# A change to a kernel

A Trainium2 kernel in raw Bass. Each change is traced through the code before it is run; then its result is given, and at the end why.

## The inputs

The reference program's inputs, by name, type and shape:

~~~text
x: float32 [1250, 1024]
src: int32 [20000]
dst: int32 [20000]
L0_gnn_W: float32 [4, 1024, 256]
L0_gnn_a_l: float32 [4, 256]
L0_gnn_a_r: float32 [4, 256]
L0_ffn_rail_maker: float32 [4, 64, 16, 16]
L0_ffn_rail_up_proj: float32 [4, 64, 64, 16]
L0_ffn_w_cproj: float32 [1024, 16384]
L1_gnn_W: float32 [1024, 1024]
L1_gnn_b: float32 [1024]
L1_ffn_w1s: float32 [1024, 256]
L1_ffn_w2s: float32 [1024, 256]
L1_ffn_w3s: float32 [256, 1024]
L1_ffn_W1: float32 [8, 1024, 256]
L1_ffn_W2: float32 [8, 1024, 256]
L1_ffn_W3: float32 [8, 256, 1024]
L1_ffn_Wg: float32 [1024, 8]
~~~

## The kernel

This version passes the check below. Parts that the changes do not touch are left out, as marked.

~~~python
from contextlib import ExitStack
import concourse.bass as bass
from concourse import mybir
F32 = mybir.dt.float32
F32R = mybir.dt.float32r
F16 = mybir.dt.float16
I32 = mybir.dt.int32
U16 = mybir.dt.uint16
ALU = mybir.AluOpType
ACT = mybir.ActivationFunctionType
AX = mybir.AxisListType
NODES = 1250
DIM = 1024
EDGES = 20000
HEADS = 4
P = 125
TILES = NODES // P
# ... lines 18 to 21 left out
HEAD_F = DIM // HEADS
# ... lines 23 to 28 left out
EXPERTS = 8
INTER = 256
SLOT = 128
SLOTS = (NODES - EXPERTS) // SLOT + EXPERTS
EXTRAS = SLOTS - EXPERTS
SLOPE = 0.2
# ... lines 35 to 52 left out
def desk_places():
    a, b, z = NODES, NODES, TILES * (HEAD_F + 1)
    lent = 3 * a + b + 3 * z
    row_a = [0, a, 2 * a, lent + 3 * b]
    row_b = [3 * a] + [lent + k * b for k in range(3)]
    zh = [3 * a + b + k * z for k in range(3)] + [lent + 3 * b + a]
# ... lines 59 to 61 left out
    return {"row_a": row_a, "row_b": row_b, "zh": zh, "w": lent - 6 * DIM, "w_last": w_last, "xt": xt, "rows": rows,
            "z": rows + 2 * HEAD_F, "size": lent + 3 * b + a + z}
DESK = desk_places()
# ... lines 65 to 72 left out
    def sem(self, name):
        semaphore = self.nc.alloc_semaphore(f"{self.stage}_{name}")
        self.spent.append(semaphore)
        return semaphore
# ... lines 77 to 81 left out
    for half in range(2):
# ... lines 83 to 88 left out
def opening(nc, ident, room, counts, ct, cnt, deg, indeg, X_all, x, w, a_l, a_r, z_d, el, er, src, dst, maker, up, combs, scales, spare, eps, desk, xz_d, z_down):
# ... lines 90 to 92 left out
    with ExitStack() as ctx:
        c = Core(nc, ctx, "open")
        src_f, dst_f = [c.sb(n, [P, 2 * CHUNKS + GROUP], F32) for n in ("src_f", "dst_f")]
        early = room[:, 2 * (4096 + 4096 + 512 + 2048):2 * TILES * NODES].bitcast(F32)
# ... lines 97 to 99 left out
        iota_i = desk[0:P, GROUP * 625:GROUP * 625 + NODES].bitcast(I32)
        iota_h = desk[0:P, GROUP * 625 + NODES:GROUP * 625 + NODES + 625].bitcast(F16)
        zeros_h = c.sb("zeros_h", [P, P], F16)
        hot_dst = [desk[0:P, GROUP * 625 + NODES + 625 + k * 64:GROUP * 625 + NODES + 625 + (k + 1) * 64].bitcast(F16)[:, 0:P] for k in range(GROUP)]
# ... lines 104 to 108 left out
        begin, before = c.sb("begin", [TILES, 1], F32), c.sb("before", [TILES, TILES], F32)
        low, low1, high = c.sb("low", [TILES, 1], F32), c.sb("low1", [TILES, 1], F32), c.sb("high", [TILES, 1], F32)
# ... lines 111 to 118 left out
        xn = spare[1][0:P, DIM:2 * DIM]
        xt = [desk[:, DESK["xt"][k]:DESK["xt"][k] + KT * P].bitcast(F16).rearrange("p (n k f) -> p n k f", n=2, k=KT) for k in range(2)]
        xt_of = [{"hi": xt[k][:, 0], "lo": xt[k][:, 1]} for k in range(2)]
        parts = [(spare[0][:, k * DIM:(k + 1) * DIM] if k < 2 else wz[:, k - 2, :]).bitcast(F16) for k in range(KT)]
# ... lines 123 to 128 left out
        mixed = spare[1][0:P, 0:DIM].bitcast(mybir.dt.bfloat16).rearrange("p (s h f) -> p s h f", s=2, h=HEADS)
# ... lines 130 to 154 left out
        edges_in, weights_in, rows_in = c.sem("edges_in"), c.sem("weights_in"), c.sem("rows_in")
# ... lines 156 to 165 left out
        x_turned, z_sum, z_set = c.sem("x_turned"), c.sem("z_sum"), c.sem("z_set")
# ... lines 167 to 172 left out
        columns = [(0, BANK), (BANK, 2 * BANK), (2 * BANK, NODES)]
# ... lines 174 to 178 left out
        with nc.Block() as block:
            @block.sync
            def _(sp):
# ... lines 182 to 191 left out
                for n, row in enumerate((a_l, a_r)):
                    sp.dma_start(rows[:, n, :], row[0:EARLY_F].partition_broadcast(128)).then_inc(rows_in, 16)
                    sp.dma_start(rows_last[:, n, :], row[EARLY_F:DIM].partition_broadcast(128)).then_inc(rows_in, 16)
# ... lines 195 to 197 left out
                for lo, hi, room_of in ((0, 2, spare[0][:, 0:2 * DIM]), (2, KT, desk[:, DESK["w"]:DESK["w"] + 6 * DIM])):
                    sp.dma_start(desk[:, DESK["w_last"] + lo * HEAD_F:DESK["w_last"] + hi * HEAD_F].bitcast(F16).rearrange("p (k n f) -> p k n f", n=2, f=HEAD_F),
                                 room_of.bitcast(F16).rearrange("p (k n f) -> p k n f", n=2, f=DIM)[:, :, :, EARLY_F:DIM]).then_inc(w_packed, 16)
                for t in range(TILES):
# ... lines 202 to 205 left out
                    rows_to(sp, counts[t * P:(t + 1) * P, :], cnt[:, t, :], u_stored)
# ... lines 207 to 218 left out
            def _(pool):
# ... lines 220 to 228 left out
                nc.gpsimd.iota(iota_i[:], [[1, NODES]], base=0, channel_multiplier=0).then_inc(iotas, 1)
# ... lines 230 to 241 left out
                for t in range(TILES):
# ... lines 243 to 245 left out
                    nc.gpsimd.tensor_copy(cnt[:, t, :], count_f).then_inc(u_ready, 1)
# ... lines 247 to 250 left out
            def _(dve):
# ... lines 252 to 286 left out
                nc.vector.tensor_scalar(low[:], low1[:], -1.0, float(CHUNKS - 1), ALU.mult, ALU.add).then_inc(step, 1)
                dve.wait_ge(step, 6)
                nc.vector.scalar_tensor_tensor(last[:], low[:], float(GROUP + 1), high[:], ALU.add, ALU.max).then_inc(step, 1)
                dve.wait_ge(step, 7)
                nc.vector.tensor_tensor(span[:], last[:], low[:], ALU.subtract).then_inc(step, 1)
# ... lines 292 to 295 left out
                nc.vector.tensor_copy(bounds[:, 0:1], low[:])
# ... lines 297 to 371 left out
                def dots(t, half):
                    if t == 0:
                        dve.wait_ge(rows_in, 64)
# ... lines 375 to 377 left out
                    for h in HEADS_OF[half]:
                        f = slice(h * HEAD_F, (h + 1) * HEAD_F)
                        for side_of, to in enumerate((el, er)):
# ... lines 381 to 431 left out
            def _(pe):
# ... lines 433 to 442 left out
                def combine():
                    pe.wait_ge(spread_set, 2)
                    pe.wait_ge(f_ready, 1)
                    for o in range(OCTETS):
# ... lines 447 to 452 left out
                        for h in range(HEADS):
                            mm = nc.tensor.matmul(ps_comb[:, o % 3, h * 128:(h + 1) * 128],
                                                  mk[:, o * HEADS + h].rearrange("p r i -> p (r i)"),
                                                  upb[:, o * HEADS + h].rearrange("p b k -> p (b k)"), start=True, stop=True)
                        mm.then_inc(comb_sum, 1)
                def half_z(t, half):
# ... lines 459 to 465 left out
                    mm.then_inc(z_sum, 1)
                def first_z():
                    pe.wait_ge(xt_lo_set, 2)
                    for k in range(KT):
                        pe.wait_ge(w_lo_set, k + 1)
                        for half in range(2):
# ... lines 472 to 475 left out
                            if k == KT - 1:
                                mm.then_inc(z_sum, 1)
# ... lines 478 to 533 left out
            def _(act):
                def root(n, lo, hi):
                    act.wait_ge(stat_set, 2 * n + 2)
                    nc.scalar.activation(std[:, lo:hi], mean_var[:, lo:hi, 1], ACT.Sqrt, bias=eps_down[:],
# ... lines 538 to 547 left out
                def x_hi(n):
                    act.wait_ge(x_turned, n + 1)
                    if n >= 2:
                        act.wait_ge(z_sum, 2 * n - 2)
# ... lines 552 to 555 left out
                def z_copy(t, half):
                    act.wait_ge(z_sum, 2 * t + half + 1)
# ... lines 558 to 562 left out
                def count_turned(t):
                    act.wait_ge(turned, t + 1)
                    for j in range(TILES):
                        cp = nc.scalar.activation(ct[:, j, t * P:(t + 1) * P], ps_t[0:P, j // 4, (j % 4) * P:(j % 4 + 1) * P],
# ... lines 567 to 573 left out
                for b in range(2):
                    up_of = nc.scalar.activation(upb[:, :, b, :], up_c.rearrange("p o (h k) -> p (o h) k", h=HEADS), ACT.Copy,
                                                 scale=side[:, b:b + 1])
                up_of.then_inc(spread_set, 1)
                for r in range(8):
                    mk_of = nc.scalar.activation(mk[:, :, r, :], mk_c.rearrange("p o (h i) -> p (o h) i", h=HEADS), ACT.Copy,
# ... lines 580 to 583 left out
                for t in range(TILES):
# ... lines 585 to 588 left out
                    nc.scalar.activation(count_f, ps_count[:, 0:NODES], ACT.Copy, accum_out=indeg[:, t:t + 1]).then_inc(f_ready, 1)
                    if t == 0:
                        root(0, 0, 2)
                        for o in range(OCTETS):
                            if o == 2:
                                x_hi(0)
                            act.wait_ge(comb_sum, o + 1)
                            nc.scalar.copy(comb[:, o, :], ps_comb[:, o % 3, :]).then_inc(comb_set, 1)
                            if o == 0:
                                act.wait_ge(w_step, 4)
                            w_hi(o)
                            if o == 5:
                                x_hi(1)
                    elif t + 1 < TILES:
                        x_hi(t + 1)
                    if t == 0:
                        root(1, 2, 3)
                    if t == 1:
                        root(2, 3, LATE)
                    if t == 4:
                        root(3, LATE, TILES)
                    z_copy(t, 0)
                    if t == 0:
                        z_copy(t, 1)
                    count_turned(t)
                    if t >= 1:
                        z_copy(t, 1)
                    if t == 1:
                        act.wait_ge(scale_step, 3)
                        nc.scalar.activation(combs["hi"][:].rearrange("p o h f -> p (o h f)"), comb.rearrange("p o f -> p (o f)"),
                                             ACT.Copy, scale=up_scale[:, 0:1].bitcast(F32)).then_inc(hi_set, 1)
def attention(nc, X, ident, ct, cnt, z_d, el, er, deg, dis, stat_parts, spare, mean_var, std, rstd, rstd_up, eps, ps, rows_d, desk, xz_d, z_down):
    HALF_T = TILES // 2
    HALF = HALF_T * P
    ZW = HEAD_F + 1
    DEEP = 4
    TAKE_LAG = 3
    BANKS = 8
    with ExitStack() as ctx:
        c = Core(nc, ctx, "att")
        row_a = [desk[0:P, a:a + NODES] for a in DESK["row_a"]]
        row_b = [desk[0:P, a:a + NODES] for a in DESK["row_b"]]
        zh = [desk[0:P, a:a + TILES * ZW].rearrange("p (t f) -> p t f", f=ZW) for a in DESK["zh"]]
        w_last = desk[:, DESK["w_last"]:DESK["w_last"] + KT * HEAD_F].bitcast(F16).rearrange("p (k n f) -> p k n f", n=2, f=HEAD_F)
        rows_last = desk[0:P, DESK["rows"]:DESK["rows"] + 2 * HEAD_F].rearrange("p (s f) -> p s f", s=2)
        xt = [desk[:, DESK["xt"][k]:DESK["xt"][k] + KT * P] for k in (1, 0, 2, 3)]
        xt_of = [b.bitcast(F16).rearrange("p (n k f) -> p n k f", n=2, k=KT) for b in xt]
        z_last = [desk[0:P, DESK["z"] + k * HEAD_F:DESK["z"] + (k + 1) * HEAD_F] for k in range(2)]
        z_order = [TILES - 1, TILES - 2] + list(range(TILES - 2))
        xt_in = [c.sem(f"xt_in{k}") for k in range(4)]
        z_sum, z_set, z_dots, z_stored = c.sem("z_sum"), c.sem("z_set"), c.sem("z_dots"), [c.sem(f"z_stored{k}") for k in range(2)]
        max_el, top, peak = [c.sb(n, [P, TILES, HEADS], F32) for n in ("max_el", "top", "peak")]
        el_low = c.sb("el_low", [P, TILES, HEADS], F32)
        cols = c.sb("cols", [P, HEADS, 2, TILES], F32)
        col_a, col_b = [cols[:, :, k].rearrange("p h t -> p t h") for k in range(2)]
        lines, last_lines = c.sb("lines", [2 * (HEADS - 2) * TILES, P], F32), c.sb("last_lines", [2 * TILES, P], F32)
        lines_turned, lines_set, lines_out = c.sem("lines_turned"), c.sem("lines_set"), c.sem("lines_out")
        last_turned, last_set, last_out = c.sem("last_turned"), c.sem("last_set"), c.sem("last_out")
        warm, first_cells = c.sb("warm", [P, 1], F32), c.sb("first_cells", [P, HALF], F32)
        rows_in = [c.sem(f"rows_in{h}") for h in range(HEADS)]
        root = c.sb("root", [P, TILES], F32)
        total, inv = c.sb("total", [P, BANKS], F32), c.sb("inv", [P, BANKS], F32)
        far = c.sb("far", [P, 1], F32)
# ... lines 652 to 657 stand in the diff
        ps_row = [ps[:, 3 * k:3 * k + 3, :] for k in range(2)]
        ps_z = [ps[0:P, 6 + k, 0:HEAD_F] for k in range(2)]
        dot_junk = [spare[k][0:P, NODES + NODES // 2:NODES + NODES // 2 + HEAD_F // 2].bitcast(mybir.dt.bfloat16) for k in range(2)]
        LAST = HEADS - 1
        SWITCH, LOW_SWITCH = 5 * TILES, 3 * TILES
        LATE_MAX = {2 + 9 * t // 2: t for t in range(TILES)}
        LATE_COLS, LATE_LINES = SWITCH - 6, SWITCH - 4
        ps_line, ps_last = ps[0:2 * (HEADS - 2) * TILES, 6, :], ps[0:2 * TILES, 2, :]
        maxima = [(t, t, 0) for t in range(TILES)] + [(TILES + t, t, h) for t in range(TILES) for h in range(1, LAST)]
        maxima += [(2 * TILES + t, t, LAST) for t in range(TILES)]
        EARLY = LAST * TILES
        FIRST_COLS = TILES + 6
        def used_masks(j):
            if j < TILES:
                return j + 1
            if j < 2 * TILES:
                return TILES + (HEADS - 2) * (j - TILES + 1)
            return EARLY + j - 2 * TILES + 1
        def maximum(dve, n):
            m, t, h = maxima[n]
            dve.wait_ge(edgeless, m + 1)
            dve.wait_ge(rows_set, (1, 2, 3, 6)[h])
            to = n % 2 if n < EARLY else 0
            if n >= 2:
                dve.wait_ge(maxed, n - 1 if n < EARLY else n)
            nc.vector.tensor_tensor_reduce(junk[to], row_a[h], no_edge[m % 2], 1.0, FAR,
                                           ALU.subtract, ALU.max, max_el[:, t, h:h + 1]).then_inc(maxed, 1)
        def mask(act, m):
            if m >= 2:
                act.wait_ge(maxed, used_masks(m - 2))
            nc.scalar.activation(no_edge[m % 2], cnt[:, m % TILES, :], ACT.Relu, bias=far[:], scale=FAR).then_inc(edgeless, 1)
        DOTS_AT = {2 * i + 3: i for i in range(TILES)}
        Z_COPY_AT = {n if n < TILES else TILES + (n - TILES) // 2: i for n, i in DOTS_AT.items()}
        def last_dots(dve, i):
            dve.wait_ge(z_set, i + 1)
            if i >= 1:
                dve.wait_ge(z_dots, i)
            for k, to in enumerate((el, er)):
                dot = nc.vector.tensor_tensor_reduce(dot_junk[k], z_last[i % 2], rows_last[:, k, :], 1.0, 0.0, ALU.mult, ALU.add,
                                                     to[:, z_order[i], LAST:HEADS])
            dot.then_inc(z_dots, 1)
        def columns_of(dve, lo, hi, done):
            at = (slice(None), slice(None), slice(lo, hi))
            nc.vector.tensor_tensor(top[at], max_el[at], er[at], ALU.add).then_inc(cols_set, 1)
            dve.wait_ge(cols_set, done + 1)
            nc.vector.scalar_tensor_tensor(peak[at], top[at], SLOPE, top[at], ALU.mult, ALU.max).then_inc(cols_set, 1)
# ... lines 704 to 709 stand in the diff
                def xt_load(i):
                    if i >= 4:
                        sp.wait_ge(z_sum, i - 3)
                    sp.dma_start(xt[i % 4], xz_d[z_order[i]]).then_inc(xt_in[i % 4], 16)
                def z_store(i):
                    t = z_order[i]
                    sp.wait_ge(z_set, i + 1)
                    rows_to(sp, z_d[t * P:(t + 1) * P, LAST * HEAD_F:DIM], z_last[i % 2], z_stored[i % 2])
                def z_load(h):
                    rows_to(sp, zh[h][:, :, 0:HEAD_F], z_d.rearrange("(t p) (h f) -> p h t f", p=P, h=HEADS)[:, h], z_in[h])
                xt_load(2)
                xt_load(3)
                z_load(0)
                for i in range(TILES):
# ... lines 724 to 731 stand in the diff
            def _(pool):
                for h in range(LAST):
                    one = nc.gpsimd.memset(zh[h][:, :, HEAD_F:ZW], 1.0)
                one.then_inc(ones_set, 1)
# ... lines 736 to 742 stand in the diff
                        dve.wait_ge(maxed, TILES)
# ... lines 744 to 752 stand in the diff
            @block.scalar
            def _(act):
                def take_rows(n, row, h):
                    act.wait_ge(rows_turned, n + 1)
                    for a, w in ((0, 4), (4, 4), (8, TILES - 8)):
                        cp = nc.scalar.copy(row[h][:, a * P:(a + w) * P], ps_row[n % 2][0:P, a // 4, 0:w * P])
                    cp.then_inc(rows_set, 1)
                def z_copy(i):
                    act.wait_ge(z_sum, i + 1)
                    if i >= 2:
                        act.wait_ge(z_dots, i - 1)
                        act.wait_ge(z_stored[i % 2], 32 * (i // 2))
                    nc.scalar.activation(z_last[i % 2], ps_z[i % 2], ACT.Copy, scale=z_down[0:P, 0:1]).then_inc(z_set, 1)
                nc.scalar.activation(root[:], deg[:], ACT.Sqrt, bias=1.0).then_inc(root_set, 1)
                act.wait_ge(far_set, 1)
# ... lines 768 to 773 stand in the diff
                    if m in (1, 2):
                        take_rows(m, row_a, m)
                    if m == TILES + 6:
                        take_rows(3, row_a, 0)
                    if m == TILES + 7:
# ... lines 779 to 784 stand in the diff
                    if n >= 2:
                        pe.wait_ge(rows_set, n - 1)
                    for t in range(TILES):
                        mm = nc.tensor.transpose(ps_row[n % 2][:, t // 4, (t % 4) * P:(t % 4 + 1) * P],
                                                 col[:, t, h:h + 1].broadcast_to((P, 128)), ident[0:P, 0:P])
                    mm.then_inc(rows_turned, 1)
                def last_z(i):
                    if i >= 2:
                        pe.wait_ge(xt_in[i % 4], 16 * ((i + 2) // 4))
                        pe.wait_ge(z_set, i - 1)
                    for k in range(KT):
                        for x_part, w_part in SPLIT:
                            mm = nc.tensor.matmul(ps_z[i % 2], xt_of[i % 4][:, x_part == "lo", k, :], w_last[:, k, w_part == "lo", :],
                                                  start=(k == 0 and x_part == w_part), stop=(k == KT - 1 and x_part == "lo"))
                    mm.then_inc(z_sum, 1)
                spread(0, el, 0)
                spread(1, el, 1)
                last_z(0)
                spread(2, el, 2)
                for i in range(1, TILES):
                    last_z(i)
                pe.wait_ge(cols_set, 4)
                spread(3, col_a, 0)
# ... lines 808 to 835 stand in the diff
            @block.sync
            def _(sp):
                sp.wait_ge(lines_set, 1)
                sp.dma_start(rows_d[2 * TILES:2 * LAST * TILES], lines[:]).then_inc(lines_out, 16)
                sp.wait_ge(lines_out, 16)
                by_row = rows_d.rearrange("(h k t) p -> h k (t p)", h=HEADS, k=2)
                def rows_back(h):
                    sp.dma_start(row_a[h], by_row[h, 0].partition_broadcast(P)).then_inc(rows_in[h], 16)
                    if h == LAST - 1:
                        sp.wait_ge(arg_set, LOW_SWITCH)
                    if h == LAST:
                        sp.wait_ge(used, SWITCH)
                    sp.dma_start(row_b[h], by_row[h, 1].partition_broadcast(P)).then_inc(rows_in[h], 16)
                for h in range(1, LAST):
                    rows_back(h)
                sp.wait_ge(last_set, 1)
                sp.dma_start(rows_d[2 * LAST * TILES:2 * HEADS * TILES], last_lines[:]).then_inc(last_out, 16)
                sp.wait_ge(last_out, 16)
                rows_back(LAST)
                rows_to(sp, zh[LAST][:, :, 0:HEAD_F], z_d.rearrange("(t p) (h f) -> p h t f", p=P, h=HEADS)[:, LAST], z_in[LAST])
            @block.gpsimd
            def _(pool):
                pool.wait_ge(used, SWITCH)
# ... lines 859 to 880 stand in the diff
                    a = bank(g, 0)
                    runs = [(a, min(HALF_T, BANKS - a))]
                    if runs[0][1] < HALF_T:
                        runs.append((0, HALF_T - runs[0][1]))
                    for b, w in runs:
                        ins = nc.vector.tensor_scalar(total[:, b:b + w], ps_o[:, b:b + w, HEAD_F], 1e-30, None, ALU.max)
                    ins.then_inc(inv_step, 1)
                    dve.wait_ge(inv_step, 2 * g + 1)
                    for b, w in runs:
                        ins = nc.vector.reciprocal(inv[:, b:b + w], total[:, b:b + w])
                    ins.then_inc(inv_step, 1)
                    dve.wait_ge(inv_step, 2 * g + 2)
                    for d in range(HALF_T):
                        b = bank(g, d)
                        to = X[:, half * HALF_T + d, h * HEAD_F:(h + 1) * HEAD_F]
                        nc.vector.scalar_tensor_tensor(to, ps_o[:, b, 0:HEAD_F], inv[:, b:b + 1], to,
                                                       ALU.mult, ALU.add).then_inc(taken, 1)
                def pair_stats(g, d):
                    if d == 0:
                        dve.wait_ge(taken, HALF_T * (g + 1))
# ... lines 901 to 910 stand in the diff
                        maximum(dve, EARLY + LATE_MAX[m])
                    if m == LATE_COLS:
                        dve.wait_ge(maxed, HEADS * TILES)
                        columns_of(dve, LAST, HEADS, 8)
                    if m > TILES and (m - TAKE_LAG) % TILES == 0:
                        g = (m - TAKE_LAG) // TILES - 1
                        take(g)
                    for g in (2, 3, 6):
                        d = m - TAKE_LAG - (g + 1) * TILES - 1
                        if 0 <= d < HALF_T:
                            pair_stats(g, d)
                def layer_of(lo, hi):
                    for t in range(lo, hi):
                        ag = nc.vector.bn_aggr(mean_var[:, t, :], stat_parts[:, t, :, :])
                    ag.then_inc(layer_set, 1)
                dve.wait_ge(parts_set, 3 * HALF_T)
                layer_of(0, HALF_T)
                dve.wait_ge(std_set, 1)
                nc.vector.reciprocal(rstd[:, 0:HALF_T], std[:, 0:HALF_T]).then_inc(rstd_set, 1)
                dve.wait_ge(rstd_set, 1)
                nc.vector.tensor_scalar(rstd_up[:, 0:HALF_T], rstd[:, 0:HALF_T], XN_UP, None, ALU.mult).then_inc(rstd_set, 1)
                dve.wait_ge(rstd_set, 2)
                for t in range(2):
                    nc.vector.tensor_scalar(xn[t], X[:, t, :], mean_var[:, t, 0:1], rstd_up[:, t:t + 1],
                                            ALU.subtract, ALU.mult).then_inc(xn_set, 1)
                dve.wait_ge(xn_set, 2)
# ... lines 937 to 956 stand in the diff
                        act.wait_ge(last_turned, 1)
                        nc.scalar.copy(last_lines[:], ps_last[:, 0:P]).then_inc(last_set, 1)
                    if m == 6:
                        act.wait_ge(lines_turned, 1)
                        nc.scalar.copy(lines[:], ps_line[:, 0:P]).then_inc(lines_set, 1)
                act.wait_ge(layer_set, 1)
                nc.scalar.activation(std[:, 0:HALF_T], mean_var[:, 0:HALF_T, 1], ACT.Sqrt, bias=eps[:]).then_inc(std_set, 1)
            @block.tensor
            def _(pe):
                pe.wait_ge(ones_set, 1)
                for m, (h, half, s) in enumerate(body):
                    g = m // TILES
                    if half == 0 and s == 0:
                        pe.wait_ge(z_in[h], 32)
                    if m == 3:
                        pe.wait_ge(cols_set, 8)
                        nc.tensor.transpose(ps_line[:, 0:P], cols[:, 1:LAST].rearrange("p h k t -> p (h k t)"),
                                            ident[0:P, 0:P]).then_inc(lines_turned, 1)
                    if m == LATE_LINES:
                        pe.wait_ge(cols_set, 12)
                        pe.wait_ge(taken, 4 * HALF_T)
                        nc.tensor.transpose(ps_last[:, 0:P], cols[:, LAST].rearrange("p k t -> p (k t)"), ident[0:P, 0:P]).then_inc(last_turned, 1)
                    if m == SWITCH:
                        pe.wait_ge(last_set, 1)
                    if m == LAST * 2 * TILES:
                        pe.wait_ge(ones_set, 2)
                    if m == TILES:
                        pe.wait_ge(lines_set, 1)
                    pe.wait_ge(wt_set, m + 1)
                    for d in range(HALF_T):
                        n = g * HALF_T + d
                        if s == 0 and n >= BANKS:
                            pe.wait_ge(taken, n - BANKS + 1)
                        mm = nc.tensor.matmul(ps_o[:, bank(g, d), 0:ZW], wt(m)[:, d * P:(d + 1) * P],
                                              zh[h][:, s, :], start=(s == 0), stop=(s == TILES - 1))
                    mm.then_inc(used, 1)
def rails(nc, X, mean_var, rstd, rstd_up, ident, combs, scales, cproj, stat_parts, w_land, row, next_scales, w_next, bias, std, eps, rooms, xt_d, ps):
    W = 2 * P
    K4 = HEADS
    OCTETS = RAILS // 8
    HALF_T = TILES // 2
    WN = HALF_T * P
    UNITS = PAIRS // 2
    STAGES = 5
    PIECES = (slice(0, W), slice(W, WN))
    SOURCE_A = ("a11", "a11", "a21", "a11", "a22", "a11", "a12")
    SOURCE_W = ("b11", "b22", "b12", "b11", "b11", "b22", "b21")
    SCALE = (0, 1, 1, 1, 2, 1, 2)
    BLOCK = {"a11": (0, 0), "a12": (1, 0), "a21": (0, 1), "a22": (1, 1)}
    AT = {"b11": (0, 0), "b12": (0, 1), "b21": (1, 0), "b22": (1, 1)}
    HIDDEN = {1: "a12", 4: "a21", 5: "a11", 6: "a22"}
    PARTS = ((0, 0, 2), (2, 4, 5), (0, 2, 4))
    TOP = {"b12": 0, "b11": 1, "b22": 2, "b21": 3}
    END = UNITS - 1
    END_A = ("a21", "a22", "a21", "a22", "a11", "a12", "a11", "a12")
    END_W = ("b12", "b11", "b22", "b21", "b22", "b21", "b12", "b11")
    END_AT = {"b12": (0, 1), "b11": (1, 1), "b22": (0, 0), "b21": (1, 0)}
    END_SCALE = (0, 0, 1, 1, 1, 1, 0, 0)
    A_TURN = (0, 1, 0, 1, 2, 3, 2, 3)
    W_TURN = (0, 1, 2, 3, 2, 3, 4, 5)
    with ExitStack() as ctx:
        c = Core(nc, ctx, "rails")
        total, inv = c.sb("total", [P, HALF_T], F32), c.sb("inv", [P, HALF_T], F32)
        xs = [c.sb(f"xs{k}", [128, NODES], F16) for k in range(2)]
        cm = [c.sb(f"cm{k}", [128, HEADS, 128], F16) for k in range(2)]
        raw = {n: c.sb(f"raw_{n}", [128, HEADS, WN], F32) for n in BLOCK}
        hid = [{n: c.sb(f"hid_{n}{k}", [128, HEADS, WN], F16) for n in ("hi", "lo")} for k in range(2)]
# ... lines 1024 to 1038 left out
        inv_step, taken, late_parts = c.sem("inv_step"), c.sem("att_taken"), c.sem("late_parts")
# ... lines 1040 to 1075 left out
        def over_units(eng, body):
            body(0, 0, 2)
            with eng.Fori(0, END // 2 - 1) as i:
                body(2 * i + 1, 1, 2)
                body(2 * i + 2, 0, 2)
            body(END - 2, 1, 2)
            body(END - 1, 0, 1)
        with nc.Block() as block:
            @block.sync
            def _(sp):
# ... lines 1086 to 1128 left out
                sp.dma_start(row[:], bias.partition_broadcast(128)).then_inc(row_in, 16)
                def body(u, left):
# ... lines 1131 to 1154 left out
                for u in range(END):
                    body(u, END - u)
# ... lines 1157 to 1161 left out
            def _(pool):
# ... lines 1163 to 1173 left out
                def body(u, b, left):
# ... lines 1175 to 1177 left out
                over_units(pool, body)
# ... lines 1179 to 1185 left out
            def _(act):
# ... lines 1187 to 1200 left out
                def gelu(name, j, before, room, junk_of):
# ... lines 1202 to 1210 left out
                    else:
                        source = ps[:, 5 + bank, 0:HEADS * P].rearrange("p (h f) -> p h f", h=HEADS)
# ... lines 1213 to 1260 left out
                for t in range(TILES - 1):
                    x_hi(t)
                    if t == 4:
                        act.wait_ge(late_layer, 1)
                        nc.scalar.activation(std[:, HALF_T:TILES], mean_var[:, HALF_T:TILES, 1], ACT.Sqrt, bias=eps[:]).then_inc(late_std, 1)
# ... lines 1266 to 1283 left out
                def body(u, b, left):
# ... lines 1285 to 1318 left out
                over_units(act, body)
# ... lines 1320 to 1332 left out
                nc.scalar.activation(std[:, HALF_T:TILES], mean_var[:, HALF_T:TILES, 1], ACT.Sqrt, bias=eps[:]).then_inc(std_set, 1)
            @block.vector
            def _(dve):
# ... lines 1336 to 1338 left out
                def attention_out():
                    sums = ps[0:P, 3:8, :]
                    nc.vector.tensor_scalar(total[:], sums[:, :, HEAD_F], 1e-30, None, ALU.max).then_inc(inv_step, 1)
                    dve.wait_ge(inv_step, 1)
                    nc.vector.reciprocal(inv[:], total[:]).then_inc(inv_step, 1)
                    dve.wait_ge(inv_step, 2)
                    for d in range(HALF_T):
                        to = X[:, HALF_T + d, (HEADS - 1) * HEAD_F:HEADS * HEAD_F]
                        nc.vector.scalar_tensor_tensor(to, sums[:, d, 0:HEAD_F], inv[:, d:d + 1], to, ALU.mult, ALU.add).then_inc(taken, 1)
                def late_stats():
                    dve.wait_ge(taken, HALF_T)
# ... lines 1350 to 1544 left out
                def body(u, b, left):
# ... lines 1546 to 1589 left out
                over_units(dve, body)
# ... lines 1591 to 1644 left out
            def _(pe):
                pe.sem_inc(acc_sum, 10)
                def turn(t):
                    if t >= 2:
                        pe.wait_ge(xn_set, t - 1)
                    if t == 1:
                        pe.wait_ge(taken, HALF_T)
# ... lines 1652 to 1659 left out
                def hidden(name, j, before, turns):
# ... lines 1661 to 1667 left out
                    for h in range(HEADS):
# ... lines 1669 to 1709 left out
                def body(u, b, left):
# ... lines 1711 to 1744 left out
                over_units(pe, body)
# ... lines 1746 to 1750 left out
def graph_layer(nc, X, mean_var, rstd, ident, w_land, w_part, row, scales, counts, dis, indeg, combs, stat_parts, std, eps,
                own, own_scales, Wg, w1s, w2s, w3s, routed, split_two, split_d, spare):
    RING = 3
# ... lines 1754 to 1756 left out
    HALF_T = TILES // 2
    ORDER = list(range(HALF_T, TILES)) + list(range(HALF_T))
    with ExitStack() as ctx:
# ... lines 1760 to 1763 left out
        cnt = [c.sb(f"cnt{k}", [P, TILES, P], U16) for k in range(RING)]
# ... lines 1765 to 1774 left out
        column_i, big = [free[:, 0:2 * NODES].bitcast(dt) for dt in (I32, F32)]
        big_u, big_hi = [free[:, 2 * NODES:3 * NODES].bitcast(dt) for dt in (U16, F16)]
        big_lo = c.sb("big_lo", [PICKS, NODES], F16)
# ... lines 1778 to 1792 left out
        land = [spare[k][:, 0:PART] for k in range(2)] + [combs["hi"][:].rearrange("p o h f -> p (o h f)").bitcast(F32)]
# ... lines 1794 to 1812 left out
        z_sum, mixed_set, h_hi_set, h_lo_set = c.sem("z_sum"), c.sem("mixed_set"), c.sem("h_hi_set"), c.sem("h_lo_set")
# ... lines 1814 to 1825 left out
        with nc.Block() as block:
            @block.sync
            def _(sp):
# ... lines 1829 to 1839 left out
                def count_load(j):
                    if j >= RING:
                        sp.wait_ge(c_hi_set, j - RING + 1)
                    sp.dma_start(cnt[j % RING][:], by_column[j]).then_inc(cnt_in[j % RING], 16)
# ... lines 1844 to 1859 left out
            def _(pool):
# ... lines 1861 to 1867 left out
                nc.gpsimd.iota(column_i[:], [[1, NODES]], base=0, channel_multiplier=0).then_inc(iotas, 1)
# ... lines 1869 to 1877 left out
                nc.gpsimd.indirect_dma_start(out=big_u[:], out_offset=None, in_=counts,
                                             in_offset=bass.IndirectOffsetOnAxis(ap=large[:, 0:1], axis=0),
                                             bounds_check=NODES - 1, oob_is_err=False).then_inc(big_in, 16)
# ... lines 1881 to 1887 left out
            def _(act):
# ... lines 1889 to 1904 left out
                def shared_load():
                    act.wait_ge(z_sum, 2 * TILES)
# ... lines 1907 to 1915 left out
                def x_hi(t):
                    act.wait_ge(turned, t + 1)
                    if t >= 2:
                        act.wait_ge(z_sum, 2 * t - 2)
# ... lines 1920 to 1922 left out
                def count_hi(j):
# ... lines 1924 to 1926 left out
                    nc.scalar.copy(cp[j % RING][:], cnt[j % RING][:]).then_inc(c_hi_set, 1)
# ... lines 1928 to 1935 left out
                nc.scalar.activation(std[:, 0:HALF_T], mean_var[:, 0:HALF_T, 1], ACT.Sqrt, bias=eps[:]).then_inc(late_std, 1)
# ... lines 1937 to 1960 left out
                nc.scalar.activation(std[:, 0:TILES - 1], mean_var[:, 0:TILES - 1, 1], ACT.Sqrt, bias=eps[:]).then_inc(std_set, 1)
            @block.vector
            def _(dve):
# ... lines 1964 to 1975 left out
                def count_own(j):
                    dve.wait_ge(cnt_in[j % RING], 16 * (j // RING) + 16)
                    diagonal = cnt[j % RING][:, j, :]
# ... lines 1979 to 1998 left out
                def large_rows():
                    dve.wait_ge(large_sum, 1)
                    sums = ps_z[2][0:PICKS, BANK:BANK + 1]
                    nc.vector.tensor_scalar(nobody[:], sums, 0.0, float(2 * NODES), ALU.is_equal, ALU.mult).then_inc(flag_set, 1)
# ... lines 2003 to 2080 left out
                for t in range(TILES):
# ... lines 2082 to 2086 left out
                    for half in range(2):
                        cols = slice(half * BANK, (half + 1) * BANK)
                        part_scales(2 * t + half)
                        dve.wait_ge(z_sum, 2 * t + half + 1)
# ... lines 2091 to 2141 left out
            def _(pe):
# ... lines 2143 to 2151 left out
                for t in range(TILES):
# ... lines 2153 to 2155 left out
                    for half in range(2):
# ... lines 2157 to 2165 left out
                        mm.then_inc(z_sum, 1)
# ... lines 2167 to 2214 left out
def experts(nc, X_all, mean_var, rstd, std, eps, stat_parts, ident, own_w1g, own_w2, own_w3, up_room, w3_room, own_scales, split_two, split_d, W3, xn_d, out):
# ... lines 2216 to 2221 left out
    with ExitStack() as ctx:
# ... lines 2223 to 2279 left out
        low, high = c.sb("low", [P, TILES], F32), c.sb("high", [P, TILES], F32)
# ... lines 2281 to 2305 left out
        with nc.Block() as block:
# ... lines 2307 to 2355 left out
            def _(pool):
# ... lines 2357 to 2376 left out
                def gather(s):
                    if s >= XG:
                        pool.wait_ge(turned, 2 * (TILES + s - XG) + 2)
                    nc.gpsimd.indirect_dma_start(out=xg[s % XG][:], out_offset=None, in_=xn_d,
                                                 in_offset=bass.IndirectOffsetOnAxis(ap=tokens[:, s:s + 1], axis=0),
                                                 bounds_check=NODES - 1, oob_is_err=False).then_inc(xg_in[s % XG], 16)
                def scatter(s):
                    pool.wait_ge(y_taken, 2 * (TILES + s) + 2)
                    nc.gpsimd.indirect_dma_start(out=out, out_offset=bass.IndirectOffsetOnAxis(ap=tokens[:, s:s + 1], axis=0),
                                                 in_=res[s % 2][:], in_offset=None, bounds_check=NODES - 1,
# ... lines 2387 to 2398 left out
            def _(act):
# ... lines 2400 to 2433 left out
                nc.scalar.activation(std[:, TILES - 1:TILES], mean_var[:, TILES - 1:TILES, 1], ACT.Sqrt, bias=eps[:]).then_inc(last_std, 1)
# ... lines 2435 to 2455 left out
            def _(dve):
# ... lines 2457 to 2565 left out
                chain(nc.vector.tensor_copy(low[:], low_i[:]))
# ... lines 2567 to 2569 left out
                nc.vector.tensor_tensor(in_lane[:], bc(lane[:], [P, TILES, SLOT], 1), bc(low[:], [P, TILES, SLOT], 2),
# ... lines 2571 to 2573 left out
                chain(nc.vector.tensor_scalar(nobody[:], ps_a[1][:, 0:SLOTS], 0.0, float(2 * NODES), ALU.is_equal, ALU.mult))
# ... lines 2575 to 2733 left out
def program(nc, out, x, src, dst, W0, a_l, a_r, maker, up, cproj, W1g, b1g, w1s, w2s, w3s, W1, W2, W3, Wg):
# ... lines 2735 to 2737 left out
    counts = scratch("counts", (NODES, NODES), U16)
    z_d = scratch("z_d", (NODES, DIM))
    xn_d = scratch("xn_d", (NODES, DIM))
    xz_d = scratch("xz_d", (KEPT, 128, KT * P))
    rows_d = scratch("rows_d", (2 * HEADS * TILES, P))
    split_d = scratch("split_d", (EXPERTS, 128, 4 * PART), F16)
    xt_d = scratch("xt_d", (2, 128, TILES, RAILS // 8 * P), F16)
    with ExitStack() as ctx:
# ... lines 2746 to 2750 left out
        el, er = keep.sb("el", [P, TILES, HEADS], F32), keep.sb("er", [P, TILES, HEADS], F32)
# ... lines 2752 to 2758 left out
        spare = [own_room[:, 0:KT * (INTER + EXPERTS)], own_room[:, KT * (INTER + EXPERTS):]]
        comb_hi = keep.sb("comb_hi", [128, RAILS // 8, HEADS, 128], F16)
        part_of = [room[:].bitcast(F16) for room in spare]
# ... lines 2762 to 2773 left out
        combs = {"hi": comb_hi, "lo": c.sb("comb_lo", [128, RAILS // 8, HEADS, 128], F16)}
        with ExitStack() as counting:
            c = Core(nc, counting, "counts")
            room = c.sb("room", [128, 2 * TILES * NODES], U16)
            ct, cnt = [room[0:P, k * TILES * NODES:(k + 1) * TILES * NODES].rearrange("p (t d) -> p t d", t=TILES) for k in range(2)]
            desk = c.sb("desk", [128, DESK["size"]], F32)
            z_down = c.sb("z_down", [128, 1], F32)
            opening(nc, ident, room, counts, ct, cnt, deg, indeg, X_all, x, W0, a_l, a_r, z_d, el, er, src, dst, maker, up, combs, scales, spare, eps, desk, xz_d, z_down)
            wide = ctx.enter_context(ExitStack())
            ps = Core(nc, wide, "wide").ps("ps", [128, 8, BANK])
            attention(nc, X, ident, ct, cnt, z_d, el, er, deg, dis, stat_parts, spare, mean_var, std, rstd, rstd_up, eps, ps, rows_d, desk, xz_d, z_down)
        recycle(nc)
        c = Core(nc, early, "carried")
        w_land = [c.sb(f"w_land{k}", [128, HEADS, DIM], F32) for k in range(2)]
# ... lines 2788 to 2791 left out
        rails(nc, X, mean_var, rstd, rstd_up, ident, combs, scales, cproj, stat_parts, w_land, row, next_scales, W1g, b1g, std, eps, spare, xt_d, ps)
        wide.close()
        graph_layer(nc, X, mean_var, rstd, ident, w_land, w_part, row, next_scales, counts, dis, indeg, combs, stat_parts, std, eps,
                    own, own_scales, Wg, w1s, w2s, w3s, (W1, W2), split_two, split_d, spare)
# ... lines 2796 to 2798 left out
def kernel(x, src, dst, L0_gnn_W, L0_gnn_a_l, L0_gnn_a_r, L0_ffn_rail_maker, L0_ffn_rail_up_proj, L0_ffn_w_cproj,
# ... lines 2800 to 2823 left out
    out = nc.dram_tensor("out", (NODES, DIM), F32, kind="ExternalOutput").ap()
# ... lines 2825 to 2827 left out
~~~

## The check

Each version is built for the chip and then run in the instruction-level simulator with its race detector on. The run must end, and the outputs must be finite and agree with the reference within bounds. A version can fail by a data race, a semaphore race, a deadlock, NaN or inf, wrong values, a read of memory that it has not written, or a refusal by the build. The simulator fills memory that was never written with NaN and refuses most reads of bytes that still belong to an earlier tile. The race detector takes semaphore waits and drains, with what follows from them, as order. Queue order serves between TensorE's matmuls and transposes, except in the row-tile case below; on another engine it does not order a compute instruction's write after an earlier compute instruction's read, whatever the distance. It also counts as data races, when nothing orders them, two engines on one PSUM bank and 32-partition quadrant, reads included; two matmuls from different row tiles of one tiling mode into one bank and quadrant; and two Pool instructions in which different Q7 cores both read or both write the same 16 partitions, the cores being counted from each operand's start partition. A wait on an engine's compute instruction covers its earlier compute instructions. Most reads of SBUF or PSUM bytes last written under another tensor's name are refused, padding included.

## Change 1, to the kernel above

~~~diff
--- before.py
+++ after.py
@@ -652,6 +652,7 @@
         z_in = [c.sem(f"z_in{k}") for k in range(HEADS)]
         edgeless, maxed, cols_set = c.sem("edgeless"), c.sem("maxed"), c.sem("cols_set")
         rows_turned, rows_set, far_set = c.sem("rows_turned"), c.sem("rows_set"), c.sem("far_set")
+        el_low_set = c.sem("el_low_set")
         ones_set, root_set, dis_set = c.sem("ones_set"), c.sem("root_set"), c.sem("dis_set")
         no_edge = [spare[k][0:P, 0:NODES] for k in range(2)]
         junk = [spare[k][0:P, NODES:NODES + NODES // 2].bitcast(mybir.dt.bfloat16) for k in range(2)]
@@ -704,6 +705,54 @@
             dve.wait_ge(cols_set, done + 2)
             nc.vector.tensor_tensor(col_a[at], er[at], peak[at], ALU.subtract).then_inc(cols_set, 1)
             nc.vector.scalar_tensor_tensor(col_b[at], er[at], SLOPE, peak[at], ALU.mult, ALU.subtract).then_inc(cols_set, 1)
+        body = [(h, half, s) for h in range(HEADS) for half in range(2) for s in range(TILES)]
+        STEPS = len(body)
+        cells = cnt[:].rearrange("p t d -> p (t d)").bitcast(F32)
+        rows_of = [row_b[h] for h in (LAST - 1, LAST)]
+        sums_of = zh[LAST].rearrange("p t f -> p (t f)")
+        pieces = [[rows_of[0][:, k * HALF:(k + 1) * HALF] for k in range(2)] + [first_cells[:], spare[1][0:P, NODES:NODES + HALF]]
+                  + [rows_of[1][:, k * HALF:(k + 1) * HALF] for k in range(2)] + [sums_of[:, k * HALF:(k + 1) * HALF] for k in range(DEEP)],
+                  [cells[:, k * HALF:(k + 1) * HALF] for k in range(6 + DEEP)]]
+        def low(m):
+            return pieces[m >= LOW_SWITCH][m % 2]
+        def arg(m):
+            return pieces[m >= SWITCH][2 + m % 2]
+        def wexp(m):
+            return pieces[m >= SWITCH][4 + m % 2]
+        def wt(m):
+            return pieces[m >= SWITCH][6 + m % DEEP]
+        low_set, arg_set, exp_set, wt_set = c.sem("low_set"), c.sem("arg_set"), c.sem("exp_set"), c.sem("wt_set")
+        used, taken, inv_step = c.sem("wt_used"), c.sem("att_taken"), c.sem("inv_step")
+        AHEAD = 2
+        def argument(dve, m):
+            h, half, s = body[m]
+            if h >= 1 and half == 0 and s == 0:
+                dve.wait_ge(rows_in[h], 32)
+            dve.wait_ge(low_set, m + 1)
+            if m >= 2:
+                dve.wait_ge(exp_set, m - 1)
+            nc.vector.scalar_tensor_tensor(arg(m), row_a[h][:, half * HALF:(half + 1) * HALF],
+                                           el[:, s, h:h + 1], low(m), ALU.add, ALU.max).then_inc(arg_set, 1)
+        def weigh(dve, m):
+            h, half, s = body[m]
+            if m >= DEEP:
+                dve.wait_ge(used, m - DEEP + 1)
+            dve.wait_ge(exp_set, m + 1)
+            nc.vector.scalar_tensor_tensor(wt(m), wexp(m), 1.0,
+                                           ct[:, s, half * HALF:(half + 1) * HALF], ALU.min, ALU.mult).then_inc(wt_set, 1)
+        def lower(act, m):
+            h, half, s = body[m]
+            if h >= 1 and half == 0 and s == 0:
+                act.wait_ge(rows_in[h], 32)
+            if m >= 2:
+                act.wait_ge(arg_set, m - 1)
+            nc.scalar.activation(low(m), row_b[h][:, half * HALF:(half + 1) * HALF], ACT.Identity,
+                                 bias=el_low[:, s, h:h + 1]).then_inc(low_set, 1)
+        def raise_e(act, k):
+            act.wait_ge(arg_set, k + 1)
+            if k >= 2:
+                act.wait_ge(wt_set, k - 1)
+            nc.scalar.activation(wexp(k), arg(k), ACT.Exp).then_inc(exp_set, 1)
         with nc.Block() as block:
             @block.sync
             def _(sp):
@@ -724,8 +773,8 @@
                     if 4 <= i + 4 < TILES:
                         xt_load(i + 4)
                     z_store(i)
-                    if i in (4, 8):
-                        z_load(i // 4)
+                z_load(1)
+                z_load(2)
                 for k in range(2):
                     sp.wait_ge(z_stored[k], 16 * TILES)
             @block.gpsimd
@@ -736,7 +785,7 @@
             @block.vector
             def _(dve):
                 nc.vector.memset(far[:], -FAR).then_inc(far_set, 1)
-                nc.vector.tensor_scalar(el_low[:, :, 0:LAST], el[:, :, 0:LAST], SLOPE, None, ALU.mult)
+                nc.vector.tensor_scalar(el_low[:, :, 0:LAST], el[:, :, 0:LAST], SLOPE, None, ALU.mult).then_inc(el_low_set, 1)
                 for n in range(EARLY):
                     maximum(dve, n)
                     if n == FIRST_COLS:
@@ -744,9 +793,13 @@
                         columns_of(dve, 0, 1, 0)
                     if n in DOTS_AT:
                         last_dots(dve, DOTS_AT[n])
+                    if n == EARLY - 3:
+                        argument(dve, 0)
                 dve.wait_ge(z_dots, TILES)
                 nc.vector.tensor_scalar(el_low[:, :, LAST:HEADS], el[:, :, LAST:HEADS], SLOPE, None, ALU.mult)
                 dve.wait_ge(maxed, EARLY)
+                argument(dve, 1)
+                weigh(dve, 0)
                 dve.wait_ge(root_set, 1)
                 nc.vector.reciprocal(dis[:], root[:]).then_inc(dis_set, 1)
                 dve.wait_ge(dis_set, 1)
@@ -768,6 +821,12 @@
                 mask(act, 0)
                 take_rows(0, row_a, 0)
                 for m in range(1, 2 * TILES):
+                    if m == 2 * TILES - 1:
+                        act.wait_ge(el_low_set, 1)
+                        act.wait_ge(rows_set, 5)
+                        act.wait_ge(z_sum, TILES)
+                        for k in range(AHEAD):
+                            lower(act, k)
                     mask(act, m)
                     if m in Z_COPY_AT:
                         z_copy(Z_COPY_AT[m])
@@ -779,6 +838,7 @@
                         take_rows(4, row_b, 0)
                 take_rows(5, row_a, LAST)
                 nc.scalar.activation(warm[:], far[:], ACT.Exp, scale=-1.0)
+                raise_e(act, 0)
             @block.tensor
             def _(pe):
                 def spread(n, col, h):
@@ -808,28 +868,10 @@
                 spread(4, col_b, 0)
                 pe.wait_ge(z_dots, TILES)
                 spread(5, el, LAST)
-        cells = cnt[:].rearrange("p t d -> p (t d)").bitcast(F32)
-        rows_of = [row_b[h] for h in (LAST - 1, LAST)]
-        sums_of = zh[LAST].rearrange("p t f -> p (t f)")
-        pieces = [[rows_of[0][:, k * HALF:(k + 1) * HALF] for k in range(2)] + [first_cells[:], spare[1][0:P, NODES:NODES + HALF]]
-                  + [rows_of[1][:, k * HALF:(k + 1) * HALF] for k in range(2)] + [sums_of[:, k * HALF:(k + 1) * HALF] for k in range(DEEP)],
-                  [cells[:, k * HALF:(k + 1) * HALF] for k in range(6 + DEEP)]]
-        def low(m):
-            return pieces[m >= LOW_SWITCH][m % 2]
-        def arg(m):
-            return pieces[m >= SWITCH][2 + m % 2]
-        def wexp(m):
-            return pieces[m >= SWITCH][4 + m % 2]
-        def wt(m):
-            return pieces[m >= SWITCH][6 + m % DEEP]
-        low_set, arg_set, exp_set, wt_set = c.sem("low_set"), c.sem("arg_set"), c.sem("exp_set"), c.sem("wt_set")
-        used, taken, inv_step = c.sem("wt_used"), c.sem("att_taken"), c.sem("inv_step")
         parts_set, layer_set, std_set, rstd_set = c.sem("parts_set"), c.sem("layer_set"), c.sem("std_set"), c.sem("rstd_set")
         xn = [spare[1][0:P, k * DIM:(k + 1) * DIM] for k in range(2)]
         xn_set = c.sem("xn_set")
         ps_o = ps[0:P]
-        body = [(h, half, s) for h in range(HEADS) for half in range(2) for s in range(TILES)]
-        STEPS = len(body)
         def bank(g, d):
             return (g * HALF_T + d) % BANKS
         with nc.Block() as block:
@@ -859,22 +901,6 @@
                 nc.gpsimd.memset(zh[LAST][:, :, HEAD_F:ZW], 1.0).then_inc(ones_set, 1)
             @block.vector
             def _(dve):
-                def argument(m):
-                    h, half, s = body[m]
-                    if h >= 1 and half == 0 and s == 0:
-                        dve.wait_ge(rows_in[h], 32)
-                    dve.wait_ge(low_set, m + 1)
-                    if m >= 2:
-                        dve.wait_ge(exp_set, m - 1)
-                    nc.vector.scalar_tensor_tensor(arg(m), row_a[h][:, half * HALF:(half + 1) * HALF],
-                                                   el[:, s, h:h + 1], low(m), ALU.add, ALU.max).then_inc(arg_set, 1)
-                def weigh(m):
-                    h, half, s = body[m]
-                    if m >= DEEP:
-                        dve.wait_ge(used, m - DEEP + 1)
-                    dve.wait_ge(exp_set, m + 1)
-                    nc.vector.scalar_tensor_tensor(wt(m), wexp(m), 1.0,
-                                                   ct[:, s, half * HALF:(half + 1) * HALF], ALU.min, ALU.mult).then_inc(wt_set, 1)
                 def take(g):
                     h, half = g // 2, g % 2
                     dve.wait_ge(used, (g + 1) * TILES)
@@ -901,10 +927,10 @@
                     t, i = (g % 2) * HALF_T + d, g // 4
                     nc.vector.bn_stats(stat_parts[:, t, i, :], X[:, t, i * BANK:(i + 1) * BANK]).then_inc(parts_set, 1)
                 for m in range(STEPS + 1):
-                    if m < STEPS:
-                        argument(m)
-                    if m >= 1:
-                        weigh(m - 1)
+                    if AHEAD <= m < STEPS:
+                        argument(dve, m)
+                    if m >= AHEAD:
+                        weigh(dve, m - 1)
                     if m == 2:
                         columns_of(dve, 1, LAST, 4)
                     if m in LATE_MAX:
@@ -937,20 +963,10 @@
             @block.scalar
             def _(act):
                 for m in range(STEPS + 1):
-                    if m < STEPS:
-                        h, half, s = body[m]
-                        if h >= 1 and half == 0 and s == 0:
-                            act.wait_ge(rows_in[h], 32)
-                        if m >= 2:
-                            act.wait_ge(arg_set, m - 1)
-                        nc.scalar.activation(low(m), row_b[h][:, half * HALF:(half + 1) * HALF], ACT.Identity,
-                                             bias=el_low[:, s, h:h + 1]).then_inc(low_set, 1)
-                    if m >= 1:
-                        k = m - 1
-                        act.wait_ge(arg_set, k + 1)
-                        if k >= 2:
-                            act.wait_ge(wt_set, k - 1)
-                        nc.scalar.activation(wexp(k), arg(k), ACT.Exp).then_inc(exp_set, 1)
+                    if AHEAD <= m < STEPS:
+                        lower(act, m)
+                    if m >= AHEAD:
+                        raise_e(act, m - 1)
                     if m + 1 in LATE_MAX:
                         mask(act, 2 * TILES + LATE_MAX[m + 1])
                     if m == LATE_LINES + 1:
~~~

### Trace

1. Hunks in order.
 - A new semaphore `el_low_set`.
 - `body`, `pieces`, `low/arg/wexp/wt`, their seven semaphores and the helpers `argument`, `weigh`, `lower`, `raise_e` move ahead of the first block; `AHEAD = 2`.
 - SP: `z_load(1)` and `z_load(2)` move from i = 4 and 8 to after the loop (zh[1], zh[2], z_in[1..2]).
 - DVE, first block: the `el_low` write increments `el_low_set`; `argument(dve, 0)` follows maximum 27; `argument(dve, 1)` and `weigh(dve, 0)` follow `maxed >= EARLY`.
 - ACT, first block: `lower` 0 and 1 come before mask 19; `raise_e(act, 0)` comes at the end.
 - The old definitions go; the second-block loops start their pieces at m = 2.

2. Coverage of the split. ACT does lower 0, 1 and raise 0 in block one. In block two, m = 2 does lower(2) and raise_e(1), and m = STEPS = 80 does only raise_e(79). DVE does argument 0, 1 and weigh 0, then argument(2), weigh(1), up to weigh(79). Each index occurs once and in the old relative order, so the counts in `low_set`, `arg_set`, `exp_set` and `wt_set` keep their meaning. At m = 2, lower(2) waits `arg_set >= 1`, argument(2) waits `low_set >= 3` and `exp_set >= 1`, and raise_e(1) waits `arg_set >= 2`, which block one supplied. At m = 50 (SWITCH) nothing differs from before.

3. Can ACT stall at m = 19? `rows_set >= 5` counts its own take_rows: one before the loop, then m = 1, 2, 16, 17, which is five. `z_sum >= 10`: Z_COPY_AT maps z_copy(9) to m = 15 (n = 21 gives 10 + 11 // 2), and z_copy(9) already waited `z_sum >= 10`. `el_low_set` comes from DVE's second instruction. No stall.

4. Can DVE stall at argument(0)? Maximum 27 uses mask 10 + 17 // 2 = 18. ACT passes mask 18 on `maxed >= used_masks(16)` = 24, then issues lower 0 and 1 without needing anything from argument(0). Mask 19 needs `maxed >= 26`, already given by maxima 0 to 25. Maximum 28 then needs mask 19. The chain runs forward only.

5. Can DVE stall at weigh(0)? It needs `exp_set >= 1`, from raise_e(0), after take_rows(5), which needs spread(5), which waits `z_dots >= 10` and `rows_set >= 4`. last_dots(9) sits at n = 21, well before. raise_e(0) needs `arg_set >= 1`, from n = 27. Nothing in that chain needs DVE's later `dis` work.

6. Contents read by lower 0 and 1: `row_b[0]` and `el_low[:, 0..1, 0:1]`. row_b[0] is written by take_rows(4) at m = 17, and the `rows_set >= 5` wait orders the same-engine read after write, which the Trainium skill says queue position does not make safe on VectorE. `el_low` heads 0 to 2 are covered by `el_low_set`. The later write `el_low[:, :, LAST:HEADS]` touches word 3 of each four, while lower reads words 0 and 4, so the bytes are disjoint. Would a detector using whole spans object? `one = nc.gpsimd.memset(zh[h][:, :, HEAD_F:ZW], 1.0)` interleaves in the same way with the unordered load of `zh[h][:, :, 0:HEAD_F]` in a kernel that passes, so strided bytes are told apart.

7. Contents read by argument 0 and 1: `row_a[0]`, `el[:, 0..1, 0]`, `low`. row_a[0] first holds the el row, then take_rows(3) at m = 16 replaces it with the col_a row. The wait `low_set >= 1` on a later ACT instruction covers that earlier copy. last_dots writes only column 3 of el. Correct values.

8. Where do the outputs land? a = b = 1250 and z = 2570, so lent = 5000 + 7710 = 12710. low(0..1) is row_b[2], lent + 1250 to 2500. wexp(0) is lent + 2500 to 3125. wt(0) is the start of zh[3], lent + 5000 to 5625. arg(0) is first_cells, a tensor of its own. arg(1) is spare[1] words 1250 to 1875, exactly the bytes of junk[1].

9. Does arg(1) trample junk[1]? Odd maxima below 30 write junk[1], the last being 29. argument(1) stands after `dve.wait_ge(maxed, EARLY)`, so all thirty are complete. Late maxima use `to = 0`. dot_junk starts at word 1875, outside. Closed.

10. Is the lent area still in use at m = 19? The w_last and xt words are read by PE; `act.wait_ge(z_sum, TILES)` follows the last matmul group, and PE waited for the xt loads. For DVE's reads of rows_last and z_last, mask 18 waited `maxed >= 24`; maximum 23 comes after last_dots(9) at n = 21, and a wait covers earlier instructions. So lower is behind all DVE reads too, and raise_e(0) and weigh(0) still more so.

11. What is left is SP's store reading `z_last` for i = 8 and 9: ACT's z_copy(9) saw only `z_stored[1] >= 128`, four stores. A z_last under row_b[2], the first half of row_b[3] or the first 625 words of zh[3] would race with it. The lines defining w_last, xt and rows are left out. What shows: z_last is `rows + 512`, 512 words long. It is not likely under row_a[3] (lent + 3750 to 5000), since take_rows(5) writes that in the same block with no store wait in the passing code. Four xt (4000), w_last (2048), rows and z_last (1024) total 7072, within the 7570 words past lent. No printed line places z_last under the new writes, so no fault is established here.

12. The moved z_loads: they read z_d columns of heads 1 and 2, while stores write columns 768 to 1024. The targets zh[1] and zh[2] lie below lent, away from the new writes. PE still waits `z_in[h] >= 32`. The final `z_stored` waits, 16 * 10 = 160 = five stores of 32, stay behind them.

13. Later users of the early results: SP rewrites row_b[2] only after `arg_set >= 30`, PE takes wt(0) after `wt_set >= 1`, and Pool's memset of zh[3] waits `used >= SWITCH`. row_a[1] and row_a[2] are reloaded in block two, after all early maxima. All operands are SBUF at partition 0 on ACT and DVE, in the same instruction forms as before. One semaphore and no SBUF is added.

14. Weighing: no deadlock cycle, no missing piece, no stale read was found. The riskiest new access is low(0..1) over the borrowed desk words, closed by `act.wait_ge(z_sum, TILES)` together with mask 18's `maxed >= 24`; the residue is the unprinted place of z_last against the last two stores. The forecast is a pass.

Verdict before the run: it passes the check (chance of passing: 83 in 100).

### Result

The version passed the check.

## Why change 1 passed

A near version failed with a data race:

~~~text
RaceCondition: Single-core race (core 0)
READ(counts_desk) without proper synchronization with prior op WRITE(counts_desk) which is Activation instruction #232, but this READ is only synchronized with Activation instructions through #227.
Prior Instruction I-4336 : ACT TensorCopy wait:S[att_rows_turned]>=5 out=[dt.float32@counts_desk_set+3750:[[20280, 125], [1, 500]]] in=[dt.float32@wide_ps_set:[[4096, 125], [1, 500]]] 
[cut]
~~~

From that version to this one:

~~~diff
--- before.py
+++ after.py
@@ -824,4 +824,5 @@
                     if m == 2 * TILES - 1:
                         act.wait_ge(el_low_set, 1)
+                        act.wait_ge(rows_set, 5)
                         act.wait_ge(z_sum, TILES)
                         for k in range(AHEAD):
~~~

The easiest place to break was the early `lower(act, k)` for k = 0 and 1. Both read columns 0 to 624 of `row_b[0]`, which starts at `3 * a` = 3750 in `desk`. `take_rows(4, row_b, 0)` writes those columns a little earlier on the same engine, in copies of 500, 500 and 250 columns.

What keeps it right is `act.wait_ge(rows_set, 5)`. take_rows runs before the loop and at m = 1, 2, 16 and 17, so the fifth increment comes from the last copy of take_rows(4), and a wait on that covers the two copies before it.

The near version lacks only that line. Its message names the prior write as an ACT TensorCopy at `counts_desk_set+3750`, 500 wide, waiting `att_rows_turned` >= 5: the first copy of take_rows(4). The read is not named; it is likely lower(0), synchronized only through #227 while the write is #232.

`act.wait_ge(z_sum, TILES)` cannot stand in, since PE issues `last_z(9)` before `spread(4, col_b, 0)`. The deciding rule is in the check's text and the message: waits, not ScalarE queue position, order the read after the write.

On a chip. No chip run of this version is shown, and a pass in the simulator leaves that open.

The trace in hindsight. Step 6 decided it: it names take_rows(4) at m = 17 as the writer and `rows_set >= 5` as the wait that orders it, and step 3 counts the five increments correctly. 

Step 11 rested on left-out lines for the place of `z_last`, and used a likelihood for `row_a[3]`. The passing run settles that doubt as far as the race detector goes: the last two stores do not race with the new early writes. It likewise supports step 6 on disjoint strided words and step 9 on junk[1].

To carry over. When a ScalarE read is moved from a later block into the block that writes its source, check for a semaphore wait that reaches the last writing instruction, even when writer and reader share the engine.
